# Final layer norm of the last graph split into two token-tile parts, across the vector, scalar, gather and store streams

A Trainium2 kernel in raw Bass, reviewed for correctness before it was run.

## The reference

~~~python
import numpy as np
import jax
import jax.numpy as jnp
def _softmax(x, axis=-1):
    return jax.nn.softmax(x, axis=axis)
def _gelu(x):
    return jax.nn.gelu(x, approximate=True)
def _silu(x):
    return jax.nn.silu(x)
def _sigmoid(x):
    return jax.nn.sigmoid(x)
def _layernorm(x, axis=-1, eps=1e-05):
    m = jnp.mean(x, axis=axis, keepdims=True)
    v = jnp.var(x, axis=axis, keepdims=True)
    return (x - m) / jnp.sqrt(v + eps)
def _scatter_add(tgt, idx, src, axis=0):
    return tgt.at[idx].add(src)
def _segment_sum(src, seg, n):
    return jax.ops.segment_sum(src, seg, n)
kernel_name = 'mk_adj_ffn_d1_adj_r2_a7053f'
def setup_inputs(seed: int=0):
    np.random.seed(seed)
    _w = jnp.asarray
    def _rec_inputs():
        import jax
        import jax.numpy as jnp
        _gk = jax.random.key(seed)
        x = -0.0005207 + 1.001 * jax.random.normal(jax.random.fold_in(_gk, 1), (16, 512, 128), jnp.float32)
        _a = jax.random.bernoulli(jax.random.fold_in(_gk, 2), 0.0078125, (16, 512, 512))
        adj = _a.astype(jnp.int32)
        return (x, adj)
    x, adj = _rec_inputs()
    def _L0_gnn_setup():
        import jax, jax.numpy as jnp
        import numpy as np
        B, N, F_IN, F_OUT = (1, 4096, 128, 128)
        ALPHA = 0.2
        NEG_INF = -9000000000000000.0
        key = jax.random.key(seed)
        ks = jax.random.split(key, 8)
        feat = jax.random.normal(ks[0], (B, N, F_IN), dtype=jnp.float32)
        adj = jax.random.randint(ks[1], (B, N, N), 0, 2, dtype=jnp.int32)
        s = 1.414 * (6.0 / (F_IN + F_OUT)) ** 0.5
        W = jax.random.uniform(ks[2], (F_IN, F_OUT), minval=-s, maxval=s, dtype=jnp.float32)
        a_1 = jax.random.normal(ks[3], (F_OUT, 1), dtype=jnp.float32) * 0.1
        a_2 = jax.random.normal(ks[4], (F_OUT, 1), dtype=jnp.float32) * 0.1
        a_12 = jax.random.normal(ks[5], (F_OUT, F_OUT), dtype=jnp.float32) * (1.0 / F_OUT ** 0.5)
        W_1 = jax.random.uniform(ks[6], (F_IN, F_OUT), minval=-s, maxval=s, dtype=jnp.float32)
        W_2 = jax.random.uniform(ks[7], (F_IN, F_OUT), minval=-s, maxval=s, dtype=jnp.float32)
        return {'feat': feat, 'adj': adj, 'W': W, 'a_1': a_1, 'a_2': a_2, 'a_12': a_12, 'W_1': W_1, 'W_2': W_2}
    _L0_gnn_all = _L0_gnn_setup()
    _L0_gnn_in = {k: v for k, v in _L0_gnn_all.items() if k in ('W', 'a_1', 'a_2', 'a_12', 'W_1', 'W_2')}
    del _L0_gnn_all
    def _L0_ffn_setup():
        import jax, jax.numpy as jnp
        import numpy as np
        B, S, H, F, E, K = (8, 2048, 128, 256, 16, 2)
        EPS = 1e-05
        key = jax.random.key(seed)
        ks = jax.random.split(key, 9)
        sc = 0.02
        return {'x': jax.random.normal(ks[0], (B, S, H), dtype=jnp.float32), 'gate_w': jax.random.normal(ks[1], (H, E), dtype=jnp.float32) * sc, 'gate_b': jnp.zeros((E,), dtype=jnp.float32), 'w1': jax.random.normal(ks[2], (E, H, F), dtype=jnp.float32) * sc, 'b1': jnp.zeros((E, F), dtype=jnp.float32), 'w2': jax.random.normal(ks[3], (E, F, H), dtype=jnp.float32) * sc, 'b2': jnp.zeros((E, H), dtype=jnp.float32), 'gamma': jnp.ones((H,), dtype=jnp.float32), 'beta': jnp.zeros((H,), dtype=jnp.float32)}
    _L0_ffn_all = _L0_ffn_setup()
    _L0_ffn_in = {k: v for k, v in _L0_ffn_all.items() if k in ('gate_w', 'gate_b', 'w1', 'b1', 'w2', 'b2', 'gamma', 'beta')}
    del _L0_ffn_all
    return {'x': x, 'adj': adj, 'L0_gnn_W': _L0_gnn_in['W'], 'L0_gnn_a_1': _L0_gnn_in['a_1'], 'L0_gnn_a_2': _L0_gnn_in['a_2'], 'L0_gnn_a_12': _L0_gnn_in['a_12'], 'L0_gnn_W_1': _L0_gnn_in['W_1'], 'L0_gnn_W_2': _L0_gnn_in['W_2'], 'L0_ffn_gate_w': _L0_ffn_in['gate_w'], 'L0_ffn_gate_b': _L0_ffn_in['gate_b'], 'L0_ffn_w1': _L0_ffn_in['w1'], 'L0_ffn_b1': _L0_ffn_in['b1'], 'L0_ffn_w2': _L0_ffn_in['w2'], 'L0_ffn_b2': _L0_ffn_in['b2'], 'L0_ffn_gamma': _L0_ffn_in['gamma'], 'L0_ffn_beta': _L0_ffn_in['beta']}
def reference(x, adj, L0_gnn_W, L0_gnn_a_1, L0_gnn_a_2, L0_gnn_a_12, L0_gnn_W_1, L0_gnn_W_2, L0_ffn_gate_w, L0_ffn_gate_b, L0_ffn_w1, L0_ffn_b1, L0_ffn_w2, L0_ffn_b2, L0_ffn_gamma, L0_ffn_beta):
    import jax
    import jax.numpy as jnp
    def _L0_gnn_ref(feat, adj, W, a_1, a_2, a_12, W_1, W_2):
        import jax, jax.numpy as jnp
        import numpy as np
        B, N, F_IN, F_OUT = (1, 4096, 128, 128)
        ALPHA = 0.2
        NEG_INF = -9000000000000000.0
        h = jnp.matmul(feat, W)
        Ax = jnp.matmul(h, a_1)
        Ay = jnp.matmul(h, a_2)
        A_xy = jnp.matmul(jnp.matmul(h, a_12), jnp.swapaxes(h, 1, 2))
        logits = jnp.swapaxes(Ax, 1, 2) + Ay + A_xy
        e = jax.nn.leaky_relu(logits, negative_slope=ALPHA)
        e = jnp.where(adj > 0, e, NEG_INF)
        attention = jax.nn.softmax(e, axis=-1)
        h_prime = jnp.matmul(attention, feat)
        h_out = jnp.matmul(feat, W_1) + jnp.matmul(h_prime, W_2)
        return jax.nn.elu(h_out)
    def _L0_ffn_ref(x, gate_w, gate_b, w1, b1, w2, b2, gamma, beta):
        import jax, jax.numpy as jnp
        import numpy as np
        B, S, H, F, E, K = (8, 2048, 128, 256, 16, 2)
        EPS = 1e-05
        gate_logits = x @ gate_w + gate_b
        topk_vals, topk_idx = jax.lax.top_k(gate_logits, K)
        topk_w = jax.nn.softmax(topk_vals, axis=-1)
        h = jax.nn.relu(jnp.einsum('bsh,ehf->bsef', x, w1) + b1)
        expert_out = jnp.einsum('bsef,efh->bseh', h, w2) + b2
        sel = jnp.take_along_axis(expert_out, topk_idx[:, :, :, None], axis=2)
        moe = jnp.sum(topk_w[..., None] * sel, axis=2)
        y = x + moe
        mu = jnp.mean(y, axis=-1, keepdims=True)
        var = jnp.var(y, axis=-1, keepdims=True)
        return (y - mu) / jnp.sqrt(var + EPS) * gamma + beta
    x = x + _L0_gnn_ref(_layernorm(x, axis=-1), adj, L0_gnn_W, L0_gnn_a_1, L0_gnn_a_2, L0_gnn_a_12, L0_gnn_W_1, L0_gnn_W_2)
    x = x + _L0_ffn_ref(_layernorm(x, axis=-1), L0_ffn_gate_w, L0_ffn_gate_b, L0_ffn_w1, L0_ffn_b1, L0_ffn_w2, L0_ffn_b2, L0_ffn_gamma, L0_ffn_beta)
    return x
_drawn_inputs = setup_inputs
def setup_inputs(seed=0):
    import zlib
    import numpy as np
    out = dict(_drawn_inputs(seed))
    spreads = {'L0_ffn_gate_b': (0.0, 0.334),
     'L0_ffn_b1': (0.0, 0.8),
     'L0_ffn_b2': (0.0, 0.308),
     'L0_ffn_gamma': (1.0, 0.2),
     'L0_ffn_beta': (0.0, 0.1)}
    factors = {'L0_gnn_a_2': 5.115, 'L0_ffn_w1': 4.955, 'L0_ffn_w2': 3.901}
    for name, (base, spread) in spreads.items():
        noise = np.random.default_rng([zlib.crc32(name.encode()), seed]).standard_normal(out[name].shape)
        drawn = base * np.exp(spread * noise) if base else spread * noise
        out[name] = jnp.asarray(drawn.astype(out[name].dtype))
    for name, factor in factors.items():
        out[name] = (out[name] * factor).astype(out[name].dtype)
    return out
~~~

## The kernel before

This version passed the check below.

Parts that the change does not touch are left out, as marked.

~~~python
from contextlib import ExitStack
import concourse.bass as bass
from concourse import mybir
F32 = mybir.dt.float32
BF16 = mybir.dt.bfloat16
I32 = mybir.dt.int32
U32 = mybir.dt.uint32
ALU = mybir.AluOpType
ACT = mybir.ActivationFunctionType
AX_X = mybir.AxisListType.X
P = 128
ALPHA = 0.2
NEG_INF = -9e15
EPS = 1e-5
def graph_attention_and_routed_experts(nc, x, adj, W, a_1, a_2, a_12, W_1, W_2, gate_w, gate_b, w1, b1, w2, b2,
                                       gamma, beta, out):
    G, N, D = x.shape
    TPG = N // P
    TILES = G * TPG
    TOK = G * N
    E, _, F = w1.shape
    FC = F // P
    K = 2
    assert D == P and N == 512 and FC == 2 and E == 16
    META = 1
    ROW = D + META
    TU = 16
    XS = 28
    YS = 16
    CH = 16
    BT = 4
    WS = 12
    NB = 8
    GROUPS = ((0, 10), (10, G))
    FULL = [(g1 - g0) * N * K // P for g0, g1 in GROUPS]
    REAL = [f + E - 1 for f in FULL]
    NT = sum(REAL)
    PLACES = [f + E for f in FULL]
    XT = sum(PLACES)
    SQ = 32
    XC = [-(-p // SQ) for p in PLACES]
    assert XT % TU == 0 and PLACES[0] % TU == 0
    TURNS = XT // TU
    BATCHES = -(-NT // BT)
    PER = 8
    SG = 3
    SD = 23
    YB = 6
    AB = 2
    VB = 4
    RB = 4
    PARTS = 3
    BURST = 4
    bins = [nc.dram_tensor(f"expert_bins_{u}", (sum(PLACES[:u + 1]) * P, ROW), F32, kind="Internal").ap()
            for u in range(2)]
    results = nc.dram_tensor("expert_results", (XT * P, D), F32, kind="Internal").ap()
    bias_parts = nc.dram_tensor("bias_parts", (PARTS, E, D), BF16, kind="Internal").ap()
    with ExitStack() as ctx:
        def sb(name, shape, dt=F32):
            return ctx.enter_context(nc.sbuf_tensor(name, shape, dt))
        def sem(name):
            return ctx.enter_context(nc.semaphore(name))
        bank = [ctx.enter_context(nc.psum_tensor(f"bank{i}", [P, 512], F32)) for i in range(8)]
        ident = sb("ident", [P, P])
        ident_bf = sb("ident_bf", [P, P], BF16)
        ones_bf = sb("ones_bf", [P, P], BF16)
        before_bf = sb("before_bf", [P, P], BF16)
        expert_no = sb("expert_no", [P, E])
        tile_row = sb("tile_row", [P, XT // SQ + 2])
        ones = sb("ones", [P, P])
        half = sb("half", [P, 2 * TPG])
        W_sb = sb("W_sb", [P, D])
        a12_sb = sb("a12_sb", [P, D])
        a1_sb = sb("a1_sb", [P, 1])
        a2_sb = sb("a2_sb", [P, 1])
        WT = sb("WT", [P, D])
        a12T = sb("a12T", [P, D])
        C_sb = sb("C_sb", [P, D])
        M_sb = sb("M_sb", [P, D])
        u1 = sb("u1", [P, 1])
# ... lines 81 to 99 left out
        with ExitStack() as graph_only:
            adj_sb = graph_only.enter_context(nc.sbuf_tensor("adj_sb", [P, TPG, N], I32))
            no_edge = graph_only.enter_context(nc.sbuf_tensor("no_edge", [P, TPG, N], BF16))
            relu4 = graph_only.enter_context(nc.sbuf_tensor("relu4", [P, 2, N], F32))
            prob = graph_only.enter_context(nc.sbuf_tensor("prob", [P, TPG, N], F32))
            vh = graph_only.enter_context(nc.sbuf_tensor("vh", [P, 2, TPG, 2 * D], F32))
            z = graph_only.enter_context(nc.sbuf_tensor("z", [P, TPG, D], F32))
            z_exp = graph_only.enter_context(nc.sbuf_tensor("z_exp", [P, TPG, D], F32))
# ... lines 108 to 208 left out
        def tiles_of(array, k):
            return array[:, k * TPG:(k + 1) * TPG] if isinstance(k, int) else array[:, bass.ds(k * TPG, TPG)]
        def xg_of(k):
            return x_sb[:, k * TPG:(k + 1) * TPG, :] if isinstance(k, int) else x_sb[:, bass.ds(k * TPG, TPG), :]
        def tile_at(array, k, i):
            t = k * TPG + i
            return array[:, bass.ds(t, 1)] if not isinstance(t, int) else array[:, t:t + 1]
        class Steps:
            def __init__(self, eng, s, turn, each, done=0):
                self.eng, self.s, self.turn, self.each, self.n = eng, s, turn, each, done
            def did(self, ins):
                ins.then_inc(self.s, 1)
                self.n += 1
            def wait(self):
                self.eng.wait_ge(self.s, self.turn * self.each + self.n)
            def end(self):
                assert self.n == self.each, (self.n, self.each)
        def turns(body, after=3):
# ... lines 227 to 256 left out
        LAG = 3
        def pos(t):
            return t if t < REAL[0] else t - REAL[0] + PLACES[0]
        STATS = {g: 46 + 10 * g for g in range(G - 2)}
        CENTRE = {g: n + 1 for g, n in STATS.items()}
        FINAL = {g: n + 5 for g, n in STATS.items()}
        ROOT = {g: n + 7 for g, n in STATS.items()}
        STORE = {g: n + 28 for g, n in STATS.items()}
        def graph_at(t, where):
            found = [g for g, n in where.items() if n == t]
            return found[0] if found else None
        def begun(where, end):
            return sum(n < end for n in where.values())
        def group_of(t):
# ... lines 271 to 285 left out
        TOKEN_BANKS, HIDDEN_BANKS, OUT_BANKS = (4, 5), (0, 1, 2, 3), (6, 7)
        ONE_OUT = 5
# ... lines 288 to 303 left out
        def stored(eng, q):
            done = [t for t in range(NT) if stored_as(t) and group_of(t) <= q and group_of(t) % SG == q % SG]
            eng.wait_ge(s_st[q % SG], 16 * len(done))
        def pairs(b):
            return range(2 * b, 2 * b + len(batch(b)) // 2)
# ... lines 309 to 321 left out
        def out_psum(t):
            return bank[out_bank(t // BT)][:, t % BT * D:(t % BT + 1) * D]
        def sums_of(g):
            return acc[:, g % AB, :]
        LATE = 5
        SPLIT_AT = 9
        CUTS = 5
        GATE_STEPS, SLOT_STEPS = 3, 6
# ... lines 330 to 334 left out
        def _(sp):
# ... lines 336 to 339 left out
            def load_x(g):
                sp.dma_start(xg_of(g), x_v[g]).then_inc(s_x[g % 3], 16)
            def load_adj(g):
                wait_for(sp, s_mask, g)
# ... lines 344 to 359 left out
            for g in range(1, G):
# ... lines 361 to 367 left out
                if g == 2:
                    sp.dma_start(b1_rows[:, :], b1.rearrange("e (c p) -> (e c) p", p=P)).then_inc(s_late, 16)
                    sp.dma_start(gamma_all[:, :], bcast(gamma, D)).then_inc(s_late, 16)
                    sp.dma_start(beta_all[:, :], bcast(beta, D)).then_inc(s_late, 16)
                if g == 4:
# ... lines 373 to 388 left out
            def store(g):
                sp.wait_ge(s_fo, g + 1)
                sp.dma_start(out_v[g], xg_of(g)).then_inc(s_out, 16)
            def load_tokens(b):
                for r in loads(b):
                    u = 0 if r[0] < REAL[0] else 1
                    if r[0] in (0, REAL[0]):
                        for g in range(GROUPS[u][1] - RB, GROUPS[u][1]):
                            bin_wait(sp, g)
                    wait_for(sp, s_y, r[-1] - XS + 1)
                    v = r[0] % XS
                    sp.dma_start(xg[:, v:v + len(r), :],
                                 bins[u][pos(r[0]) * P:(pos(r[-1]) + 1) * P, :].rearrange("(t p) r -> p t r", p=P)).then_inc(
                        s_xg[r[0] // BT % (XS // BT)], 16)
            def store_results(t):
                r = stored_as(t)
                if r:
                    sp.wait_ge(s_y, r[-1] + 1)
                    v = y_slot(t)
                    sp.dma_start(results[pos(t) * P:(pos(r[-1]) + 1) * P, :].rearrange("(t p) d -> p t d", p=P),
                                 y[:, v:v + len(r), :]).then_inc(s_st[group_of(t) % SG], 16)
            for n in range(NT + SD):
                if n < NT and n % BT == 0:
                    load_tokens(n // BT)
                if n >= SD:
                    store_results(n - SD)
                if graph_at(n, STORE) is not None:
                    store(graph_at(n, STORE))
            for g in range(begun(STORE, NT + SD), G - 1):
                store(g)
            for h in range(2):
                sp.wait_ge(s_half_out, h + 1)
                sp.dma_start(out_v[G - 1][:, 2 * h:2 * h + 2, :],
                             xg_of(G - 1)[:, 2 * h:2 * h + 2, :]).then_inc(s_out, 16)
            sp.wait_ge(s_out, 16 * (G + 1))
        @block.gpsimd
        def _(pool):
            nc.gpsimd.memset(ident[:, :], 0.0)
            nc.gpsimd.memset(before_bf[:, :], 1.0)
            nc.gpsimd.memset(ones_bf[:, :], 1.0)
            nc.gpsimd.memset(ones[:, :], 1.0)
            nc.gpsimd.memset(half[:, :], -0.5).then_inc(s_early, 1)
            pool.wait_ge(s_early, 1)
            nc.gpsimd.affine_select(ident[:, :], ident[:, :], [[-1, P]], ALU.not_equal, 1.0, base=0,
                                    channel_multiplier=1)
            nc.gpsimd.affine_select(before_bf[:, :], before_bf[:, :], [[1, P]], ALU.is_gt, 0.0, base=0,
                                    channel_multiplier=-1).then_inc(s_early, 1)
            pool.wait_ge(s_early, 2)
            nc.gpsimd.tensor_copy(ident_bf[:, :], ident[:, :])
            nc.gpsimd.iota(expert_no[:, :], [[1, E]], base=0, channel_multiplier=0,
                           allow_small_or_imprecise_dtypes=True)
            for u in range(2):
                at = XC[0] * u
                last = nc.gpsimd.iota(tile_row[:, at:at + XC[u]], [[P * SQ, XC[u]]], base=u * PLACES[0] * P,
                                      channel_multiplier=P, allow_small_or_imprecise_dtypes=True)
            last.then_inc(s_const, 1)
            def rstds(o, n, made, done):
                pool.wait_ge(made, n)
                settle(pool)
                nc.gpsimd.tensor_scalar(var_eps[:, o:o + TPG], mv[:, o:o + TPG, 1:2].rearrange("p a b -> p (a b)"), EPS,
                                        None, ALU.add).then_inc(s_pow[o // TPG], 1)
                pool.wait_ge(s_pow[o // TPG], n)
                if o == 0:
                    wait_for(pool, s_feat, n - 1)
                nc.gpsimd.tensor_tensor(rstd[:, o:o + TPG], var_eps[:, o:o + TPG], half[:, o:o + TPG],
                                        ALU.pow).then_inc(done, 1)
            def scatter_row(g, i, j):
                r = g % RB
# ... lines 457 to 460 left out
                nc.gpsimd.indirect_dma_start(bins[u], bass.IndirectOffsetOnAxis(ap=slots[:, g, i, j:j + 1], axis=0),
                                             row_out[:, r, j, i, :], None).then_inc(s_bin[r], 16)
            def after_masked(k, i):
                if has(k, 0):
# ... lines 465 to 480 left out
                    after_prob(k, 1)
                    scatter_row(k - 4, 1, 0)
                    after_masked(k, 1)
                    scatter_row(k - 4, 1, 1)
                if has(k, -2):
                    rstds(0, k + 3, s_mv1, s_rs1)
                if has(k, 4):
                    scatter_row(k - 4, 2, 0)
                if has(k, 2) and k <= G:
                    rstds(TPG, k - 1, s_mv2, s_rs2)
                if has(k, 4):
                    after_masked(k, 2)
                    scatter_row(k - 4, 2, 1)
                    after_masked(k, 3)
                    scatter_row(k - 4, 3, 0)
                    after_prob(k, 3)
                    scatter_row(k - 4, 3, 1)
            turns(body, 4)
            def gather_results(g):
                b, q = g % YB, last_group(g)
                for old in range(last_group(g - 1) + 1 if g else 0, q + 1):
                    stored(pool, old)
                wait_for(pool, s_sum, g - YB + 1)
                rows = (pos(max(t for t in range(NT) if group_of(t) == q)) + 1) * P
                for i in range(TPG):
                    for j in range(K):
                        pool.wait_ge(s_y, tiles_for_gather(g, i * K + j))
                        done = s_yy_late if g == G - 1 and i >= 2 else s_yy[b]
                        nc.gpsimd.indirect_dma_start(yy[:, b, i, j * D:(j + 1) * D], None, results[0:rows, :],
                                                     bass.IndirectOffsetOnAxis(ap=slots[:, g, i, j:j + 1],
                                                                               axis=0)).then_inc(done, 16)
            pool.wait_ge(s_blank_results, 16)
            for g in range(G):
                gather_results(g)
        @block.scalar
        def _(act):
            act.dma_start(W_sb[:, :], W).then_inc(s_first_w, 16)
            act.dma_start(a12_sb[:, :], a_12).then_inc(s_first_w, 16)
            act.preload_act_table(ACT.Exp)
            act.dma_start(W21[:, 0:D], W_2).then_inc(s_gnn_w, 16)
            act.dma_start(W21[:, D:2 * D], W_1).then_inc(s_gnn_w, 16)
            def copied(ins):
                ins.then_inc(s_wt_sb, 1)
            act.wait_ge(s_wt, 1)
            copied(nc.scalar.copy(WT[:, :], bank[0][:, 0:P]))
            copied(nc.scalar.copy(a12T[:, :], bank[0][:, P:2 * P]))
            act.wait_ge(s_wt, 2)
            copied(nc.scalar.copy(C_sb[:, :], bank[1][:, 0:D]))
            copied(nc.scalar.copy(u1[:, :], bank[1][:, D:D + 1]))
            copied(nc.scalar.copy(u2[:, :], bank[1][:, D + 1:D + 2]))
            def pt_copy(g, i):
                n = g * TPG + i
                act.wait_ge(s_pt, n + 1)
                wait_for(act, s_pv, n + 1 - TPG)
                nc.scalar.copy(probT[:, i, :], bank[2 + i % 2][:, :]).then_inc(s_pto if i % 2 else s_pte, 1)
            def relu(k, i):
                act.wait_ge(s_s, k * TPG + i + 1)
# ... lines 538 to 636 left out
            def final_root_of(g):
                act.wait_ge(s_fvar, g + 1)
                nc.scalar.activation(final_root[:, g % VB, :], final_var[:, g % VB, :], ACT.Sqrt).then_inc(s_root, 1)
            g = G - 1
            pt_copy(g, 0)
# ... lines 642 to 648 left out
            elu_exp(g - 1)
            pt_copy(g, 2)
            gate_weights(g - 2)
            rows_out(g - 2)
            pt_copy(g, 3)
            tokens_copy(1)
            elu_exp(g)
            tokens_copy(2)
            for b in range(1, BATCHES):
                for p in pairs(b):
                    hidden_relu(p)
                if b + 2 < BATCHES:
                    tokens_copy(b + 2)
                if b == 1:
                    rows_copy(g - 1)
                if b == 2:
                    gate_weights(g - 1)
                    rows_out(g - 1)
                if b == 3:
                    rows_copy(g)
                if b == 4:
                    gate_weights(g)
                    rows_out(g)
                    act.preload_act_table(ACT.Sqrt)
                for t in batch(b):
                    if graph_at(t, ROOT) is not None:
                        final_root_of(graph_at(t, ROOT))
            for g in range(begun(ROOT, NT), G):
                final_root_of(g)
        @block.tensor
        def _(pe):
            mm = nc.tensor.matmul
            def keep_warm(n):
                for _ in range(n):
                    mm(bank[7][:, 0:P], ident[:, :], ident[:, :], start=True, stop=True)
            pe.wait_ge(s_const, 1)
            keep_warm(3)
            pe.wait_ge(s_first_w, 16 * 4)
            nc.tensor.transpose(bank[0][:, 0:P], W_sb[:, :], ident[:, :])
            nc.tensor.transpose(bank[0][:, P:2 * P], a12_sb[:, :], ident[:, :]).then_inc(s_wt, 1)
            pe.wait_ge(s_wt_sb, 2)
            mm(bank[1][:, 0:D], a12T[:, :], WT[:, :], start=True, stop=True)
            mm(bank[1][:, D:D + 1], WT[:, :], a1_sb[:, :], start=True, stop=True)
            mm(bank[1][:, D + 1:D + 2], WT[:, :], a2_sb[:, :], start=True, stop=True).then_inc(s_wt, 1)
            pe.wait_ge(s_wt_sb, 3)
            mm(bank[2][:, 0:D], WT[:, :], C_sb[:, :], start=True, stop=True).then_inc(s_wt, 1)
            pe.wait_ge(s_gnn_w, 16 * 2)
            mm(bank[3][:, 0:2 * D], ones[:, :], W21[:, :], start=True, stop=True)
            pe.wait_ge(s_wt_sb, 5)
            mm(bank[1][:, 2 * D:2 * D + 1], ones[:, :], u1[:, :], start=True, stop=True).then_inc(s_wt, 1)
            def prob_transposes(g, i):
                pe.wait_ge(s_exp, g * TPG + i + 1)
                wait_for(pe, s_pto if i % 2 else s_pte, g * 2 + i // 2)
                for c in range(TPG):
                    last = nc.tensor.transpose(bank[2 + i % 2][:, c * P:(c + 1) * P], prob[:, i, c * P:(c + 1) * P],
                                               ident[:, :])
                last.then_inc(s_pt, 1)
# ... lines 706 to 712 left out
            def values(g, b, i):
                if i == 0:
                    wait_for(pe, s_z, g)
                    pe.wait_ge(s_hv_sb, 2 * g + 2)
                pe.wait_ge(s_pto if i % 2 else s_pte, g * 2 + i // 2 + 1)
                for c in range(TPG):
                    last = mm(bank[6][:, i * P:(i + 1) * P], probT[:, i, c * P:(c + 1) * P], vh[:, b, c, 0:D],
# ... lines 720 to 887 left out
        def _(dve):
            V = nc.vector
            def xt(k, i):
                t = k * TPG + i
                return x_sb[:, t, :] if isinstance(t, int) else x_sb[:, bass.ds(t, 1), :].rearrange("p a d -> p (a d)")
            def mask(k):
                dve.wait_ge(s_adj, 16 * (k + 1))
                wait_for(dve, s_s, k * TPG)
                V.tensor_scalar(no_edge[:, :, :], adj_sb[:, :, :], 0.0, NEG_INF, ALU.is_le, ALU.mult).then_inc(s_mask, 1)
            def stats(k, o, s_stats, s_made):
                settle(dve)
# ... lines 899 to 908 left out
            def scores(k, i):
# ... lines 910 to 912 left out
                V.tensor_tensor_reduce(prob[:, i, :], bank[i % 2][:, :], relu4[:, i % 2, :], -ALPHA, 3e38,
                                       ALU.add, ALU.min, row_min[:, i:i + 1]).then_inc(s_em, 1)
            def inverse_sums(g):
                dve.wait_ge(s_exp, (g + 1) * TPG)
                V.reciprocal(rinv[:, :], tiles_of(row_sum, g)).then_inc(s_rinv, 1)
            def elu_parts(g, b):
                dve.wait_ge(s_rinv, g + 1)
# ... lines 920 to 925 left out
            def elu_sum(g):
# ... lines 927 to 930 left out
                dve.wait_ge(s_e, g + 1)
                zs.wait()
                zs.did(V.scalar_tensor_tensor(out=xg_of(g), in0=z_exp[:, :, :], scalar=1.0, in1=xg_of(g),
                                              op0=ALU.min, op1=ALU.add))
                zs.wait()
                zs.end()
            def feature_shift(g):
                dve.wait_ge(s_rs1, g + 1)
                wait_for(dve, s_feat, g)
                V.scalar_tensor_tensor(out=feat_shift[:, :], in0=mv[:, 0:TPG, 0:1].rearrange("p a b -> p (a b)"), scalar=-1.0,
                                       in1=rstd[:, 0:TPG], op0=ALU.mult, op1=ALU.mult).then_inc(s_fshift, 1)
            def rows(g):
                dve.wait_ge(s_rs2, g + 1)
# ... lines 944 to 968 left out
            def bias_cut():
                c = Steps(dve, s_cut, 0, CUTS)
                dve.wait_ge(s_b2, 16)
                c.did(V.tensor_copy(b2_part[:, 0, :], b2_rows[:, :]))
                c.wait()
                c.did(V.tensor_tensor(b2_rest[:, 0, :], b2_rows[:, :], b2_part[:, 0, :], ALU.subtract))
                c.wait()
                c.did(V.tensor_copy(b2_part[:, 1, :], b2_rest[:, 0, :]))
                c.wait()
                c.did(V.tensor_tensor(b2_rest[:, 1, :], b2_rest[:, 0, :], b2_part[:, 1, :], ALU.subtract))
                c.wait()
                c.did(V.tensor_copy(b2_part[:, 2, :], b2_rest[:, 1, :]))
                c.end()
# ... lines 982 to 1032 left out
            def gate(g):
# ... lines 1034 to 1037 left out
                s.did(V.tensor_tensor(logit[:, :, :], bank[7][:, E:E + TPG * E].rearrange("p (a e) -> p a e", a=TPG),
                                      gate_bias[:, :].rearrange("p (a e) -> p a e", a=1).to_broadcast((P, TPG, E)), ALU.add))
                s.wait()
                settle(dve)
                for i in range(TPG):
                    last = V.max(top[:, i, :], logit[:, i, :])
                s.did(last)
                s.wait()
                settle(dve)
                for i in range(TPG):
                    V.max_index(top_no[:, i, :], top[:, i, :], logit[:, i, :])
                wait_for(dve, s_gtanh, g)
                V.tensor_tensor(gap[:, :], top[:, :, 1:2].rearrange("p a b -> p (a b)"),
                                top[:, :, 0:1].rearrange("p a b -> p (a b)"), ALU.subtract).then_inc(s_gap, 1)
                dve.wait_ge(s_gap, g + 1)
                s.did(V.tensor_tensor(onehot[:, :, :].rearrange("p (a k) e -> p a k e", k=K),
                                      expert_no[:, :].rearrange("p (a k e) -> p a k e", a=1, k=1).to_broadcast((P, TPG, K, E)),
                                      top_no[:, :, 0:K].rearrange("p a (k e) -> p a k e", e=1).to_broadcast((P, TPG, K, E)),
                                      ALU.is_equal))
                s.wait()
                oh = onehot[:, :, :].rearrange("p (a k) e -> p a k e", k=K)
                V.tensor_tensor(member[:, :, :], oh[:, :, 0, :], oh[:, :, 1, :], ALU.add).then_inc(s_member, 1)
                s.end()
            def slot(g):
# ... lines 1062 to 1069 left out
                s.did(V.tensor_tensor(from_new[:, :, :], bank[7][:, E:(TPG + 1) * E].rearrange("p (a e) -> p a e", a=TPG),
                                      each(over[:, g, :]), ALU.add))
                s.wait()
                V.tensor_scalar(grown[:, :], grown_up[:, :], 0x7FFF & ~(P - 1), None, ALU.bitwise_and)
                s.did(V.tensor_tensor(place[:, :, :], from_new[:, :, :], each(tail_end[:, g, :]), ALU.add))
                s.wait()
                V.tensor_tensor_scan(seg_end[:, g, :], grown[:, :], zeros[:, :],
                                     float(u * PLACES[0] * P) if g == GROUPS[u][0] else seg_end[:, g - 1, E - 1:E],
                                     ALU.add, ALU.add)
                s.did(V.tensor_tensor(past_old[:, :], grown[:, :], tail_end[:, g, :], ALU.add))
                if g + 1 < GROUPS[u][1]:
                    V.tensor_tensor(over[:, g + 1, :], over_new[:, :], grown[:, :], ALU.subtract)
                s.wait()
                V.scalar_tensor_tensor(out=new_end[:, :], in0=grown[:, :], scalar=0.0, in1=seg_end[:, g, :],
                                       op0=ALU.is_gt, op1=ALU.mult)
                s.did(V.tensor_tensor(jump[:, :], seg_end[:, g, :], past_old[:, :], ALU.subtract))
                s.wait()
                s.did(V.scalar_tensor_tensor(out=jumped[:, :, :], in0=from_new[:, :, :], scalar=0.0, in1=each(jump[:, :]),
                                             op0=ALU.is_ge, op1=ALU.mult))
                if g + 1 < GROUPS[u][1]:
                    V.tensor_tensor(tail_end[:, g + 1, :], tail_end[:, g, :], new_end[:, :], ALU.max)
                s.wait()
                V.tensor_tensor(place[:, :, :], place[:, :, :], jumped[:, :, :], ALU.add).then_inc(s_place, 1)
                dve.wait_ge(s_place, g + 1)
                s.did(V.tensor_tensor(picked[:, :, :].rearrange("p (a k) e -> p a k e", k=K),
                                      onehot[:, :, :].rearrange("p (a k) e -> p a k e", k=K),
                                      place[:, :, :].rearrange("p a (k e) -> p a k e", k=1).to_broadcast((P, TPG, K, E)),
                                      ALU.mult))
                s.wait()
                with nc.allow_low_precision(reason="summed in float32; row numbers are whole"):
                    V.tensor_reduce(slots[:, g, :, :].rearrange("p a k -> p (a k)"), picked[:, :, :], AX_X,
                                    ALU.add).then_inc(s_slot, 1)
                s.end()
            def tile_table(u):
# ... lines 1104 to 1110 left out
                tb.did(V.tensor_tensor(passed[u][:, :, :], ends, rows_of.to_broadcast((SQ, XC[u], n)), ALU.is_le))
                tb.wait()
                tb.did(V.tensor_reduce(segment[u][:, :, 0:1].rearrange("p a b -> p (a b)"), passed[u][:, :, :], AX_X, ALU.add))
                tb.wait()
                tb.did(V.transpose(segment_row[u][:, :], segment[u][:, :, :].rearrange("p a b -> p (a b)")))
                tb.wait()
                tb.did(V.tensor_copy(segment_i[0:1, at:at + PLACES[u]], segment_row[u][0:1, 0:PLACES[u]]))
                tb.wait()
                V.tensor_scalar(expert_i[0:1, at:at + PLACES[u]], segment_i[0:1, at:at + PLACES[u]], E - 1, None,
                                ALU.bitwise_and).then_inc(s_tab_done, 1)
# ... lines 1121 to 1138 left out
            def add_beta(g):
                V.scalar_tensor_tensor(out=xg_of(g), in0=xg_of(g), scalar=-1.0,
                                       in1=beta_all[:, :].rearrange("p (a d) -> p a d", a=1).to_broadcast((P, TPG, D)),
                                       op0=ALU.add, op1=ALU.add).then_inc(s_beta, 1)
            def out_of(t):
                v = t % XS
# ... lines 1145 to 1148 left out
                V.scalar_tensor_tensor(out=y[:, y_slot(t), :], in0=out_psum(t), scalar=xg[:, v, D:D + 1], in1=xg[:, v, 0:D],
                                       op0=ALU.mult, op1=ALU.add).then_inc(s_y, 1)
            def final_stats(g):
                dve.wait_ge(s_yy[g % YB], 16 * TPG * K * (g // YB + 1))
                wait_for(dve, s_fo, g - AB + 1)
                V.tensor_tensor(sums_of(g).rearrange("p (a d) -> p a d", a=TPG), yy[:, g % YB, :, 0:D], yy[:, g % YB, :, D:2 * D],
                                ALU.add).then_inc(s_sum, 1)
                dve.wait_ge(s_sum, g + 1)
                for i in range(TPG):
                    r = V.bn_stats(bn[:, i, :], sums_of(g)[:, i * P:(i + 1) * P])
                r.then_inc(s_fs, 1)
            def final_variance(g):
                dve.wait_ge(s_fs, g + 1)
                for i in range(TPG):
                    r = V.bn_aggr(final_mv[:, g % VB, i, :], bn[:, i, :])
                r.then_inc(s_fmv, 1)
            def variance_eps(g):
                dve.wait_ge(s_fmv, g + 1)
                V.tensor_scalar(final_var[:, g % VB, :], final_mv[:, g % VB, :, 1:2].rearrange("p a b -> p (a b)"), K * K * EPS,
                                None, ALU.add).then_inc(s_fvar, 1)
            def centre(g):
                for i in range(TPG):
                    o = sums_of(g)[:, i * P:(i + 1) * P]
                    r = V.scalar_tensor_tensor(out=o, in0=o, scalar=final_mv[:, g % VB, i, 0:1], in1=gamma_all[:, :],
                                               op0=ALU.subtract, op1=ALU.mult)
                r.then_inc(s_centred, 1)
            def final_sum(g):
                dve.wait_ge(s_frs, g + 1)
                dve.wait_ge(s_centred, g + 1)
                dve.wait_ge(s_beta, g + 1)
                for i in range(TPG):
                    r = V.scalar_tensor_tensor(out=xt(g, i), in0=sums_of(g)[:, i * P:(i + 1) * P],
                                               scalar=final_rstd[:, g % VB, i:i + 1], in1=xt(g, i), op0=ALU.mult, op1=ALU.add)
                r.then_inc(s_fo, 1)
            def final_newton(g):
                n = Steps(dve, s_newton, g, 3)
                v = g % VB
                dve.wait_ge(s_root, g + 1)
                n.did(V.reciprocal(final_rstd[:, v, :], final_root[:, v, :]))
                n.wait()
                n.did(V.scalar_tensor_tensor(out=final_half[:, v, :], in0=final_rstd[:, v, :], scalar=-0.5,
                                             in1=final_rstd[:, v, :], op0=ALU.mult, op1=ALU.mult))
                n.wait()
                n.did(V.tensor_tensor(final_half[:, v, :], final_half[:, v, :], final_var[:, v, :], ALU.mult))
                n.wait()
                V.scalar_tensor_tensor(out=final_rstd[:, v, :], in0=final_half[:, v, :], scalar=1.5,
                                       in1=final_rstd[:, v, :], op0=ALU.add, op1=ALU.mult).then_inc(s_frs, 1)
                n.end()
            g = G - 1
# ... lines 1198 to 1209 left out
            for t in range(NT):
                b = t // BT
                if t % BT == 0:
                    weights_copies(b + 3)
                out_of(t)
                if t == 3:
                    gate(g - 1)
                    rows(g)
                if t == 5:
                    slot(g - 1)
                if t == 11:
                    gate(g)
                if t == 15:
                    slot(g)
                if t == 17:
                    tile_table(1)
                if 18 <= t < 18 + 2 * G and t % 2:
                    add_beta((t - 18) // 2)
                if graph_at(t, STATS) is not None:
                    final_stats(graph_at(t, STATS))
                    final_variance(graph_at(t, STATS))
                    variance_eps(graph_at(t, STATS))
                if graph_at(t, CENTRE) is not None:
                    centre(graph_at(t, CENTRE))
                if graph_at(t, FINAL) is not None:
                    final_newton(graph_at(t, FINAL))
                    final_sum(graph_at(t, FINAL))
            def last_stats():
                g = G - 1
                b = g % YB
                dve.wait_ge(s_fo, g)
                for h in range(2):
                    if h == 0:
                        dve.wait_ge(s_yy[b], 16 * TPG * K * (g // YB) + 16 * 2 * K)
                    else:
                        dve.wait_ge(s_yy_late, 16 * 2 * K)
                    V.tensor_tensor(sums_of(g)[:, 2 * h * P:(2 * h + 2) * P].rearrange("p (a d) -> p a d", a=2),
                                    yy[:, b, 2 * h:2 * h + 2, 0:D], yy[:, b, 2 * h:2 * h + 2, D:2 * D],
                                    ALU.add).then_inc(s_sum, 1)
                    dve.wait_ge(s_sum, g + 1 + h)
                    for i in range(2 * h, 2 * h + 2):
                        r = V.bn_stats(bn[:, i, :], sums_of(g)[:, i * P:(i + 1) * P])
                r.then_inc(s_fs, 1)
            def last_sum():
                g = G - 1
                dve.wait_ge(s_frs, g + 1)
                dve.wait_ge(s_centred, g + 1)
                dve.wait_ge(s_beta, g + 1)
                for i in range(TPG):
                    r = V.scalar_tensor_tensor(out=xt(g, i), in0=sums_of(g)[:, i * P:(i + 1) * P],
                                               scalar=final_rstd[:, g % VB, i:i + 1], in1=xt(g, i), op0=ALU.mult, op1=ALU.add)
                    if i % 2:
                        r.then_inc(s_half_out, 1)
            first, centred, ended = begun(STATS, NT), begun(CENTRE, NT), begun(FINAL, NT)
            for g in range(ended, G - 1):
                if g >= first:
                    final_stats(g)
                    final_variance(g)
                    variance_eps(g)
                if g >= centred:
                    centre(g)
                final_newton(g)
                final_sum(g)
            last_stats()
            final_variance(G - 1)
            variance_eps(G - 1)
            centre(G - 1)
            final_newton(G - 1)
            last_sum()
_INS = ["x", "adj", "L0_gnn_W", "L0_gnn_a_1", "L0_gnn_a_2", "L0_gnn_a_12", "L0_gnn_W_1", "L0_gnn_W_2", "L0_ffn_gate_w",
        "L0_ffn_gate_b", "L0_ffn_w1", "L0_ffn_b1", "L0_ffn_w2", "L0_ffn_b2", "L0_ffn_gamma", "L0_ffn_beta"]
def kernel(**inputs):
    import numpy as _np
    import concourse.bacc as _bacc
    from concourse import mybir as _mybir
    from concourse.bass_utils import run_bass_kernel_spmd as _run
    nc = _bacc.Bacc("TRN2", target_bir_lowering=False, num_devices=1)
    arrays, args = {}, []
    for name in _INS:
        a = _np.ascontiguousarray(inputs[name])
        arrays[f"in_{name}_dram"] = a
        args.append(nc.dram_tensor(f"in_{name}_dram", a.shape, _mybir.dt.from_np(a.dtype), kind="ExternalInput").ap())
    out = nc.dram_tensor("out_0_dram", arrays["in_x_dram"].shape, _mybir.dt.float32, kind="ExternalOutput").ap()
    graph_attention_and_routed_experts(nc, *args, out)
    r = _run(nc, [arrays], core_ids=[0])
    return r.results[0]["out_0_dram"]
~~~

## The change

The last graph's closing layer norm used to run its chain (variance, square root, Newton step, weighted sum) once over all four token tiles, so nothing could finish before the last gathered rows had arrived. The change runs the whole chain per part, tiles 0–1 and then tiles 2–3, as listed in `LAST_PARTS`. The first part is normalised and stored while the gathers of the second are still in flight. The scalar engine takes one square root per part, and the store loop and gather semaphores read the same table.

~~~diff
--- before.py
+++ after.py
@@ -49,8 +49,9 @@
     AB = 2
     VB = 4
     RB = 4
     PARTS = 3
+    LAST_PARTS = ((0, 2), (2, 4))
     BURST = 4
     bins = [nc.dram_tensor(f"expert_bins_{u}", (sum(PLACES[:u + 1]) * P, ROW), F32, kind="Internal").ap()
             for u in range(2)]
     results = nc.dram_tensor("expert_results", (XT * P, D), F32, kind="Internal").ap()
@@ -415,12 +416,11 @@
                 if graph_at(n, STORE) is not None:
                     store(graph_at(n, STORE))
             for g in range(begun(STORE, NT + SD), G - 1):
                 store(g)
-            for h in range(2):
-                sp.wait_ge(s_half_out, h + 1)
-                sp.dma_start(out_v[G - 1][:, 2 * h:2 * h + 2, :],
-                             xg_of(G - 1)[:, 2 * h:2 * h + 2, :]).then_inc(s_out, 16)
+            for c, (i0, i1) in enumerate(LAST_PARTS):
+                sp.wait_ge(s_half_out, c + 1)
+                sp.dma_start(out_v[G - 1][:, i0:i1, :], xg_of(G - 1)[:, i0:i1, :]).then_inc(s_out, 16)
             sp.wait_ge(s_out, 16 * (G + 1))
         @block.gpsimd
         def _(pool):
             nc.gpsimd.memset(ident[:, :], 0.0)
@@ -504,9 +504,9 @@
                 rows = (pos(max(t for t in range(NT) if group_of(t) == q)) + 1) * P
                 for i in range(TPG):
                     for j in range(K):
                         pool.wait_ge(s_y, tiles_for_gather(g, i * K + j))
-                        done = s_yy_late if g == G - 1 and i >= 2 else s_yy[b]
+                        done = s_yy_late if g == G - 1 and i >= LAST_PARTS[1][0] else s_yy[b]
                         nc.gpsimd.indirect_dma_start(yy[:, b, i, j * D:(j + 1) * D], None, results[0:rows, :],
                                                      bass.IndirectOffsetOnAxis(ap=slots[:, g, i, j:j + 1],
                                                                                axis=0)).then_inc(done, 16)
             pool.wait_ge(s_blank_results, 16)
@@ -672,10 +672,14 @@
                     act.preload_act_table(ACT.Sqrt)
                 for t in batch(b):
                     if graph_at(t, ROOT) is not None:
                         final_root_of(graph_at(t, ROOT))
-            for g in range(begun(ROOT, NT), G):
+            for g in range(begun(ROOT, NT), G - 1):
                 final_root_of(g)
+            for c, (i0, i1) in enumerate(LAST_PARTS):
+                v = (G - 1) % VB
+                act.wait_ge(s_fvar, G + c)
+                nc.scalar.activation(final_root[:, v, i0:i1], final_var[:, v, i0:i1], ACT.Sqrt).then_inc(s_root, 1)
         @block.tensor
         def _(pe):
             mm = nc.tensor.matmul
             def keep_warm(n):
@@ -1233,34 +1237,54 @@
                     centre(graph_at(t, CENTRE))
                 if graph_at(t, FINAL) is not None:
                     final_newton(graph_at(t, FINAL))
                     final_sum(graph_at(t, FINAL))
-            def last_stats():
+            def last_part(c, i0, i1):
                 g = G - 1
-                b = g % YB
-                dve.wait_ge(s_fo, g)
-                for h in range(2):
-                    if h == 0:
-                        dve.wait_ge(s_yy[b], 16 * TPG * K * (g // YB) + 16 * 2 * K)
-                    else:
-                        dve.wait_ge(s_yy_late, 16 * 2 * K)
-                    V.tensor_tensor(sums_of(g)[:, 2 * h * P:(2 * h + 2) * P].rearrange("p (a d) -> p a d", a=2),
-                                    yy[:, b, 2 * h:2 * h + 2, 0:D], yy[:, b, 2 * h:2 * h + 2, D:2 * D],
-                                    ALU.add).then_inc(s_sum, 1)
-                    dve.wait_ge(s_sum, g + 1 + h)
-                    for i in range(2 * h, 2 * h + 2):
-                        r = V.bn_stats(bn[:, i, :], sums_of(g)[:, i * P:(i + 1) * P])
+                b, v, m = g % YB, g % VB, i1 - i0
+                if c == 0:
+                    dve.wait_ge(s_fo, g)
+                    dve.wait_ge(s_yy[b], 16 * TPG * K * (g // YB) + 16 * i1 * K)
+                else:
+                    dve.wait_ge(s_yy_late, 16 * m * K)
+                whole = sums_of(g)[:, i0 * P:i1 * P]
+                V.tensor_tensor(whole.rearrange("p (a d) -> p a d", a=m), yy[:, b, i0:i1, 0:D], yy[:, b, i0:i1, D:2 * D],
+                                ALU.add).then_inc(s_sum, 1)
+                dve.wait_ge(s_sum, g + 1 + c)
+                for i in range(i0, i1):
+                    r = V.bn_stats(bn[:, i, :], sums_of(g)[:, i * P:(i + 1) * P])
                 r.then_inc(s_fs, 1)
-            def last_sum():
-                g = G - 1
-                dve.wait_ge(s_frs, g + 1)
-                dve.wait_ge(s_centred, g + 1)
+                dve.wait_ge(s_fs, g + 1 + c)
+                for i in range(i0, i1):
+                    r = V.bn_aggr(final_mv[:, v, i, :], bn[:, i, :])
+                r.then_inc(s_fmv, 1)
+                dve.wait_ge(s_fmv, g + 1 + c)
+                V.tensor_scalar(final_var[:, v, i0:i1], final_mv[:, v, i0:i1, 1:2].rearrange("p a b -> p (a b)"), K * K * EPS,
+                                None, ALU.add).then_inc(s_fvar, 1)
+                for i in range(i0, i1):
+                    o = sums_of(g)[:, i * P:(i + 1) * P]
+                    r = V.scalar_tensor_tensor(out=o, in0=o, scalar=final_mv[:, v, i, 0:1], in1=gamma_all[:, :],
+                                               op0=ALU.subtract, op1=ALU.mult)
+                r.then_inc(s_centred, 1)
+                n = Steps(dve, s_newton, g + c, 3)
+                dve.wait_ge(s_root, g + 1 + c)
+                n.did(V.reciprocal(final_rstd[:, v, i0:i1], final_root[:, v, i0:i1]))
+                n.wait()
+                n.did(V.scalar_tensor_tensor(out=final_half[:, v, i0:i1], in0=final_rstd[:, v, i0:i1], scalar=-0.5,
+                                             in1=final_rstd[:, v, i0:i1], op0=ALU.mult, op1=ALU.mult))
+                n.wait()
+                n.did(V.tensor_tensor(final_half[:, v, i0:i1], final_half[:, v, i0:i1], final_var[:, v, i0:i1], ALU.mult))
+                n.wait()
+                V.scalar_tensor_tensor(out=final_rstd[:, v, i0:i1], in0=final_half[:, v, i0:i1], scalar=1.5,
+                                       in1=final_rstd[:, v, i0:i1], op0=ALU.add, op1=ALU.mult).then_inc(s_frs, 1)
+                n.end()
+                dve.wait_ge(s_frs, g + 1 + c)
+                dve.wait_ge(s_centred, g + 1 + c)
                 dve.wait_ge(s_beta, g + 1)
-                for i in range(TPG):
+                for i in range(i0, i1):
                     r = V.scalar_tensor_tensor(out=xt(g, i), in0=sums_of(g)[:, i * P:(i + 1) * P],
-                                               scalar=final_rstd[:, g % VB, i:i + 1], in1=xt(g, i), op0=ALU.mult, op1=ALU.add)
-                    if i % 2:
-                        r.then_inc(s_half_out, 1)
+                                               scalar=final_rstd[:, v, i:i + 1], in1=xt(g, i), op0=ALU.mult, op1=ALU.add)
+                r.then_inc(s_half_out, 1)
             first, centred, ended = begun(STATS, NT), begun(CENTRE, NT), begun(FINAL, NT)
             for g in range(ended, G - 1):
                 if g >= first:
                     final_stats(g)
@@ -1269,14 +1293,10 @@
                 if g >= centred:
                     centre(g)
                 final_newton(g)
                 final_sum(g)
-            last_stats()
-            final_variance(G - 1)
-            variance_eps(G - 1)
-            centre(G - 1)
-            final_newton(G - 1)
-            last_sum()
+            for c, part in enumerate(LAST_PARTS):
+                last_part(c, *part)
 _INS = ["x", "adj", "L0_gnn_W", "L0_gnn_a_1", "L0_gnn_a_2", "L0_gnn_a_12", "L0_gnn_W_1", "L0_gnn_W_2", "L0_ffn_gate_w",
         "L0_ffn_gate_b", "L0_ffn_w1", "L0_ffn_b1", "L0_ffn_w2", "L0_ffn_b2", "L0_ffn_gamma", "L0_ffn_beta"]
 def kernel(**inputs):
     import numpy as _np
~~~

## The check

The check is the build for the chip, then a run in the instruction-level simulator with its race detector on. The run must end, and the outputs must be finite and agree with the reference within bounds. The ways it can end:

A. it passes
B. a data race: two accesses to the same memory (SBUF, PSUM or DRAM) that nothing orders, a PSUM bank conflict among them
C. a semaphore race: a wait that different increments can meet, or an increment or clear that is not ordered with a wait and can change what the wait sees
D. deadlock or hang: instructions wait on each other for ever, whether the build finds the cycle, the simulator stops, or the run times out
E. NaN or inf turns up in an output or on the way
F. wrong values: finite, but they differ from the reference by more than the check allows
G. a read of memory that was never written or still holds another tile's data, or an access out of bounds
H. the build refuses the kernel: no space, an operand or instruction that the hardware rules do not allow, or a check of the builder such as low-precision accumulation
I. the chip stops the program with an error

## The review, before the run

The constants are G = 16, TPG = 4, K = 2, YB = 6, VB = 4, AB = 2. REAL = [95, 63], so NT = 158. The last graph is g = 15, with b = 3, v = 3, and `acc` slot 1.

**Semaphore counts (highest risk).** Several semaphores that got one increment for the last graph now get two.
- Graphs 0..14 leave `s_sum`, `s_fs`, `s_fmv`, `s_fvar`, `s_root`, `s_centred` and `s_frs` at 15. `last_part` raises each to 16 and then 17, except `s_root`, which the scalar engine raises. The vector waits are `g + 1 + c`, which is 16 and 17.
- The scalar engine waits `s_fvar` at `G + c`, again 16 and 17, and increments `s_root` once per part.
- Its preceding loop now stops at `G - 1`. `begun(ROOT, NT)` is 11, so it covers graphs 11..14 and `s_root` stands at 15 beforehand.
- `Steps(dve, s_newton, g + c, 3)` uses turns 15 and 16. Earlier graphs contribute 45, so part 0 ends at 48 and part 1 at 51. `n.end()` sees three steps each time.
- `s_half_out` gets one increment per part, and SP waits `c + 1`. `s_out` receives 15 + 2 stores, which matches `16 * (G + 1)`.
- `s_fo` is not raised by the last graph. The wait `s_fo >= 15` is met by graph 14.
- The wait on `s_sum` in `gather_results` needs at most 10, so the extra increment cannot disturb it.

**Gather waits.** `s_yy[3]` carries 8 DMAs each from graphs 3 and 9 (256), plus four from tiles 0–1 (64). The wait is 16·4·2·2 + 16·2·2 = 320, the full total. `s_yy_late` gets four DMAs and the wait is 16·2·2 = 64. Both are complete counts, so a partial DMA completion cannot satisfy them. The split index `LAST_PARTS[1][0]` is 2, as before.

**Deadlock.** Vector part 0 waits on the scalar engine, which needs only part 0's `s_fvar`. Part 1's rows need the Pool gathers, which depend on `s_y`, `s_st` and old `s_sum` values, none of them produced by part 0. SP issues all `store_results` before it reaches the final stores. No cycle forms.

**Buffers.**
- `acc` slot 1: last used by graph 13. `s_fo >= 15` covers its readers, and the two parts touch disjoint columns.
- `bn`: graph 14's aggregation is complete before `variance_eps(14)`. Part 1 uses entries 2–3 only.
- `final_mv`, `final_var`, `final_root`, `final_half` and `final_rstd` at v = 3 were last used by graph 11, whose `final_sum` has finished.
- `final_root[2:4]` is written after `s_fvar` reaches 17, which follows part 0's reciprocal in vector order. `final_var[2:4]` is written after `s_root >= 16`, so part 0's scalar read is over. Even a coarse overlap test would find these ordered.
- `x_sb`: SP reads tiles 0–1 while the vector engine writes tiles 2–3, which are separate bytes. The old code had this overlap too.

**Same-engine hazards on VectorE.** The Trainium skill page on VectorE perf modes warns that one vector instruction reading its predecessor's result without a semaphore can see stale data. Each producer here has a wait:
- sums on `s_sum`
- statistics on `s_fs`
- aggregates on `s_fmv`, before both the eps add and the centring
- each Newton step on `n.wait()`
- the final sum on `s_frs` and `s_centred`

The increment sits on the last instruction of each pair, the pattern the old code used.

**Shapes and numerics.** `whole.rearrange(..., a=m)` has m = 2. The `[:, v, i0:i1, 1:2]` view is a shorter form of the old one. The arithmetic per tile is unchanged, including `K * K * EPS`. The Sqrt table is preloaded earlier and nothing after it on that engine needs Exp. All operands start at partition 0.

**Least trusted place.** The `s_fvar`/`s_root` handshake between the scalar tail and `last_part` deserves the least trust, because both sides had to change together. The numbers agree at 16 and 17.

Chances: A 95%, B 1.5%, C 1%, D 1%, E 0.2%, F 0.6%, G 0.3%, H 0.3%, I 0.1%.
Forecast: A.

## The result

The version passed the check. It also gave the right result on a Trainium2 chip.

## Which parts matter

Each of these was run through the same check:

- the change without its part at lines 419 to 422 (from `for h in range(2):`) of the kernel before: passed the check
- the change without its part at lines 676 to 678 (from `for g in range(begun(ROOT, NT), G):`) of the kernel before: deadlocked ("DeadlockException: Deadlock detected! / simulate(): machine quiescent with 9 timeline(s) still parked — deadlock: /   core 0 I-16502: parked on SemWait { wait: SyncWait { sync_type: semaphore, id: 210, ant_name: Some("final_root_made"), wait_mode: sem_ge_imm, wait_value: Some(17), wait_reg: None }, receive_overhead_ns: 7 }")

## Why

The last graph is g = 15. Its buffers sit at `b = 3`, `v = 3` and `acc` slot 1. The change takes one chain over four tiles and runs it twice over two, so the main risk is a semaphore value that one side raises twice and the other expects once.

**The square-root handshake.** The scalar engine first runs `for g in range(begun(ROOT, NT), G - 1):`. `ROOT` is 53 + 10·g and NT is 158, so 11 graphs are done inside the batches. This loop covers graphs 11 to 14 and leaves `s_root` at 15.

The new loop then waits `act.wait_ge(s_fvar, G + c)`, which is 16 and 17, and raises `s_root` once per part. The vector stream raises `s_fvar` to 16, waits for `s_root` 16, finishes part 0, raises `s_fvar` to 17 and waits for `s_root` 17. For each part the vector stream raises `s_fvar` before it waits on `s_root`, and the scalar engine's answer needs nothing from the vector stream beyond that, so no cycle forms.

The run without this scalar part decides the point. The old loop ends with graph 15, makes one square root after `s_fvar` reaches 16, and leaves `s_root` at 16. No later scalar line raises it. The vector stream passes part 0 and reaches `dve.wait_ge(s_root, g + 1 + c)` in part 1, where the value is 17. The tool reports a wait on "final_root_made" with `wait_value: Some(17)`. The line that names that semaphore is left out, but of the waits printed on `s_root` only this one has the value 17.

Raising `s_root` by two after a single activation over all four columns at `s_fvar` 16 would also have been wrong. The square root would read `final_var[:, 3, 2:4]` before part 1 writes it, while it still holds graph 11's values. That was not run.

**The Newton steps.** `Steps(dve, s_newton, g + c, 3)` uses turns 15 and 16, so part 0 waits at 46, 47 and 48, and part 1 at 49, 50 and 51. With `g` in place of `g + c`, part 1's waits would already be met. Each Newton step could then read its predecessor's result unordered. That was not run.

**Gathered rows.** `s_yy[3]` holds 128 from graph 3, 128 from graph 9 and 64 from tiles 0–1. The wait is 256 + 64 = 320, the full total. Tiles 2–3 count on `s_yy_late`, and the wait is 64. Neither wait can be met by a mixture of half-finished transfers. The gather's `LAST_PARTS[1][0]` is 2, the same split as before.

**Buffers.** `dve.wait_ge(s_fo, g)` is 15, so the users of `acc` slot 1 (graph 13) and of `v = 3` (graph 11) have finished. The two parts use disjoint columns. Inside a part, waits on `s_sum`, `s_fs`, `s_fmv`, `s_frs` and `s_centred` at `g + 1 + c` stand between producer and reader.

**The store.** `s_half_out` rises once per part, after the last tile of the part, and SP waits `c + 1`. The run that kept the old store loop also passed. With parts (0, 2) and (2, 4), the old slices `2 * h:2 * h + 2` and waits `h + 1` are the same, so this piece only moves numbers into the table.

The evidence does not settle other splits. With its gathers in flight together with the second part's, as the gather loop issues them here, a third part would need a gather semaphore of its own, because a wait on part of the count of a shared `s_yy_late` can be met by a mixture of half-finished transfers; it would also need a larger total than `16 * (G + 1)`. The gather and vector pieces were not run apart, and no time is shown.

## On a chip

The chip run was reported right, so the values are confirmed there as well. What stays open is whether the earlier start of part 0 saves time, since no timing is shown. The chip's special danger here is a vector instruction reading its predecessor's result with no semaphore, which the Trainium skill's page on VectorE perf modes reports as measured stale; the code puts a wait between each such pair in `last_part`.

## The review in hindsight

The forecast was right. The deciding step was the count across engines: "`begun(ROOT, NT)` is 11, so it covers graphs 11..14 and `s_root` stands at 15 beforehand", followed by 16 and 17 on both sides. The review also named this handshake as the least trusted place, "because both sides had to change together". The run without the scalar part deadlocked on the value 17.

A small inaccuracy remains. The list under "Several semaphores that got one increment for the last graph now get two" includes `s_sum`. The old `last_stats` already raised `s_sum` once per half and waited `g + 1 + h`, so there was no new increment for `gather_results` to tolerate. The conclusion does not depend on it.

The review treated the store-loop edit as one more count to check. It could have said that with these two parts the edit leaves both slices and waits unchanged, which the other run bears out.

## What to carry to other kernels

When a stage that ran once is split into parts, list every semaphore the stage raises or waits on, and write the value before it, after each part, and at each wait on every engine. A helper on another engine that answers once per stage must answer once for each part that waits on it, after that part's data is written; here, leaving it at one answer deadlocked the kernel at the second part's wait. Separate the edits that change a count from those that only move a constant into a table, because here one edit of the second kind, the store loop, could be dropped without failing the check.
